# A change to a kernel

A Trainium2 kernel in Tile. Each change is traced through the code before it is run; then its result is given, and at the end why.

## The inputs

The reference program's inputs, by name, type and shape:

~~~text
L0_attn_x: float32 [4, 2048, 512]
L0_attn_mu_r: float32 [512]
L0_attn_mu_k: float32 [512]
L0_attn_mu_v: float32 [512]
L0_attn_wkv_w: float32 [512]
L0_attn_wkv_u: float32 [512]
L0_attn_Wr: float32 [512, 512]
L0_attn_Wk: float32 [512, 512]
L0_attn_Wv: float32 [512, 512]
L0_attn_Wo: float32 [512, 512]
L0_ffn_W1: float32 [2048, 512]
L0_ffn_W2: float32 [512, 2048]
L0_ffn_W3: float32 [2048, 512]
~~~

## The kernel

This version passes the check below.

~~~python
from contextlib import ExitStack
import concourse.bass as bass
import concourse.tile as tile
from concourse import mybir
from concourse.bass import ds, ts
from concourse._compat import with_exitstack
F32 = mybir.dt.float32
AF = mybir.ActivationFunctionType
ALU = mybir.AluOpType
PSUM = bass.MemoryType.PSUM
DRAM = bass.MemoryType.DRAM
P = 128
H = 512
TB = 2 * H
TP = TB // P
OFF = 4
EPS = 1e-5
PP0 = -1e38
class InOrder:
    def __init__(self, tc, engine):
        self.tc, self.engine = tc, engine
    def __getattr__(self, op):
        issue = getattr(self.engine, op)
        def ordered(*args, **kwargs):
            return self.tc.keep_in_program_order(issue(*args, **kwargs))
        return ordered
@with_exitstack
def tile_rwkv_attn_hadamard_ffn(
    ctx: ExitStack,
    tc: tile.TileContext,
    x: bass.AP,
    xT: bass.AP,
    vecs: bass.AP,
    wrT: bass.AP,
    wkT: bass.AP,
    wvT: bass.AP,
    woT: bass.AP,
    w1T: bass.AP,
    w2T: bass.AP,
    w3T: bass.AP,
    had: bass.AP,
    outT: bass.AP,
    n_batch: int,
):
    nc = tc.nc
    NT, C = x.shape
    F = w1T.shape[1]
    NB = C // P
    KH = NB // 2
    NF = F // P
    NR = (NF + NB) // 2
    n_blocks = NT // TB
    per_batch = n_blocks // n_batch
    pe, dve, act, pool, sp = (InOrder(tc, e) for e in (nc.tensor, nc.vector, nc.scalar, nc.gpsimd, nc.sync))
    const = ctx.enter_context(tc.tile_pool(name="const", bufs=1))
    ring_a = ctx.enter_context(tc.tile_pool(name="ring_a", bufs=3))
    ring_b = ctx.enter_context(tc.tile_pool(name="ring_b", bufs=2))
    small = ctx.enter_context(tc.tile_pool(name="small", bufs=2))
    ps = ctx.enter_context(tc.tile_pool(name="ps", bufs=1, space=PSUM))
    dram = ctx.enter_context(tc.tile_pool(name="dram", bufs=1, space=DRAM))
    up_w = dram.tile([NF, P, 7, KH, P], F32, name="up_w")
    fold_w = dram.tile([NF, P, C], F32, name="fold_w")
    down_w = dram.tile([P, NR, 7, KH, P], F32, name="down_w")
    stat_d = dram.tile([n_blocks, 2, TB], F32, name="stat_d")
    hid = const.tile([P, NF, TB], F32, name="hid")
    xnT = const.tile([P, NB, OFF + TB], F32, name="xnT")
    tf = const.tile([P, 4, KH, H], F32, name="tf")
    r_sb, k_sb, v_sb = (const.tile([P, NB, TB], F32, name=n) for n in ("r_sb", "k_sb", "v_sb"))
    sa, sb = (const.tile([P, OFF + TB], F32, name=n) for n in ("sa", "sb"))
    e1b, e1 = (const.tile([P, TB], F32, name=n) for n in ("e1b", "e1"))
    banks = [ps.tile([P, H], F32, name=f"bank{b}") for b in range(8)]
    turn = [0]
    def bank():
        turn[0] += 1
        return banks[(turn[0] - 1) % 8]
    x_tok = k_sb.rearrange("p b t -> p (b t)").rearrange("p (t c) -> p t c", c=C)
    spread = v_sb[:, 0:2, :]
    stage = [v_sb[:, 2 + s // 2, ts(s % 2, H)] for s in range(4)]
    u2_of = [e1b[:, ts(g, H)] for g in range(KH)]
    x22_of = [e1[:, ts(g, H)] for g in range(KH)]
    mix_of = {1: tf.rearrange("p f k t -> p (f k t)").rearrange("p (b t) -> p b t", t=TB)}
    mix_of[2], mix_of[0] = hid[:, NF // 2 : NF // 2 + NB, :], hid[:, NF // 2 + NB : NF, :]
    vec = const.tile([P, 5, NB], F32, name="vec")
    omm = const.tile([P, 3, NB], F32, name="omm")
    weff = const.tile([P, NB], F32, name="weff")
    had_sb = const.tile([P, P], F32, name="had_sb")
    neg_half = const.tile([P, TP], F32, name="neg_half")
    carry = const.tile([P, NB, 3], F32, name="carry")
    def load_tokens(i):
        sp.dma_start(out=x_tok, in_=x[ds(i * TB, TB), :].rearrange("(p t) c -> p t c", p=P))
    def load_channels(i):
        sp.dma_start(out=xnT[:, :, OFF : OFF + TB], in_=xT[:, ds(i * TB, TB)].rearrange("(b p) t -> p b t", p=P))
    def statistics(i):
        st = small.tile([P, TP, nc.vector.BN_STATS_DIM], F32, tag="st", name=f"st_{i}")
        mv = small.tile([P, TP, nc.vector.BN_AGGR_DIM], F32, tag="mv", name=f"mv_{i}")
        rs = small.tile([P, 2, TP], F32, tag="rs", name=f"rs_{i}")
        for t in range(TP):
            dve.bn_stats(out=st[:, t, :], in_=x_tok[:, t, :])
        for t in range(TP):
            dve.bn_aggr(out=mv[:, t, :], in_=st[:, t, :])
        dve.tensor_scalar(rs[:, 0, :], mv[:, :, 1], EPS, None, ALU.add)
        pool.tensor_tensor(rs[:, 0, :], rs[:, 0, :], neg_half, ALU.pow)
        dve.scalar_tensor_tensor(rs[:, 1, :], mv[:, :, 0], -1.0, rs[:, 0, :], ALU.mult, ALU.mult)
        sp.dma_start(out=stat_d[i].rearrange("s (p t) -> p s t", p=P), in_=rs)
        sp.dma_start(out=spread, in_=stat_d[i].unsqueeze(0).to_broadcast([P, 2, TB]))
    def token_before(i):
        if i % per_batch == 0:
            dve.memset(xnT[:, :, OFF - 1 : OFF], 0.0)
        else:
            dve.tensor_copy(xnT[:, :, OFF - 1 : OFF], xnT[:, :, OFF + TB - 1 : OFF + TB])
    def normalize():
        for b in range(NB):
            eng = dve if b < KH else pool
            for s, op in ((0, ALU.mult), (1, ALU.add)):
                xb = xnT[:, b, OFF : OFF + TB]
                eng.tensor_tensor(xb, xb, spread[:, s, :], op)
    def mixed(kind):
        m = mix_of[kind]
        for b in range(NB):
            act.activation(m[:, b, :], xnT[:, b, OFF - 1 : OFF - 1 + TB], AF.Copy, scale=omm[:, kind, b : b + 1])
            dve.scalar_tensor_tensor(
                m[:, b, :], xnT[:, b, OFF : OFF + TB], vec[:, kind, b : b + 1], m[:, b, :], ALU.mult, ALU.add
            )
    def load_square(i, kind):
        t = ring_b.tile([P, NB, C], F32, tag="b", name=f"w_{i}_{kind}")
        sp.dma_start(out=t, in_=(wrT, wkT, wvT)[kind].rearrange("(b p) h -> p b h", p=P))
        return t
    def projected(kind, w, h, half):
        pt = bank()
        for b in range(NB):
            pe.matmul(
                pt, lhsT=w[:, b, ts(h, P)], rhs=mix_of[kind][:, b, ts(half, H)], start=(b == 0), stop=(b == NB - 1)
            )
        dst = (r_sb, k_sb, v_sb)[kind][:, h, ts(half, H)]
        if kind == 0:
            act.activation(dst, pt, AF.Tanh, scale=0.5)
        else:
            act.copy(dst, pt)
    def wkv(h):
        w_h, u_h = weff[:, h : h + 1], vec[:, 4, h : h + 1]
        r, k, v = r_sb[:, h, :], k_sb[:, h, :], v_sb[:, h, :]
        a0, a1, b0, b1 = sa[:, OFF - 1 : OFF - 1 + TB], sa[:, OFF : OFF + TB], sb[:, OFF - 1 : OFF - 1 + TB], sb[:, OFF : OFF + TB]
        first_a, first_b, last_a, last_b = a0[:, 0:1], b0[:, 0:1], a1[:, TB - 1 : TB], b1[:, TB - 1 : TB]
        tt, stt, scan, copy = dve.tensor_tensor, dve.scalar_tensor_tensor, dve.tensor_tensor_scan, dve.tensor_copy
        cy = [carry[:, h, n : n + 1] for n in range(3)]
        def exp(t):
            act.activation(t, t, AF.Exp)
        copy(first_a, cy[0])
        scan(a1, w_h.to_broadcast([P, TB]), k, first_a, ALU.add, ALU.max)
        tt(b1, k, a1, ALU.subtract)
        yield
        stt(e1b, a0, w_h, a1, ALU.add, ALU.subtract)
        stt(e1, k, u_h, a0, ALU.add, ALU.max)
        stt(k, k, u_h, e1, ALU.add, ALU.subtract)
        tt(e1, a0, e1, ALU.subtract)
        copy(cy[0], last_a)
        yield
        exp(b1)
        exp(e1b)
        yield
        copy(first_a, cy[1])
        tt(a1, b1, v, ALU.mult)
        scan(a1, e1b, a1, first_a, ALU.mult, ALU.add)
        copy(cy[1], last_a)
        yield
        exp(k)
        exp(e1)
        yield
        copy(first_b, cy[2])
        scan(b1, e1b, b1, first_b, ALU.mult, ALU.add)
        copy(cy[2], last_b)
        tt(v, k, v, ALU.mult)
        yield
        num, den = e1, e1b
        tt(den, e1, b0, ALU.mult)
        tt(den, den, k, ALU.add)
        dve.reciprocal(den[:, 0:H], den[:, 0:H])
        yield
        dve.reciprocal(den[:, H:TB], den[:, H:TB])
        yield
        tt(num, e1, a0, ALU.mult)
        tt(num, num, v, ALU.add)
        stt(r, r, 1.0, num, ALU.add, ALU.mult)
        stt(r, r, 0.5, den, ALU.mult, ALU.mult)
        yield
    def half_of(kh, half):
        return xnT[:, kh * KH : (kh + 1) * KH, OFF + half * H : OFF + (half + 1) * H]
    b11, b12, b21, b22 = half_of(0, 0), half_of(0, 1), half_of(1, 0), half_of(1, 1)
    t1, t2, t3, t4 = (tf[:, n] for n in range(4))
    def token_forms():
        sub = ALU.subtract
        pool.tensor_tensor(t1, b12, b11, sub)
        pool.tensor_tensor(t2, b22, t1, sub)
        pool.tensor_tensor(t3, b22, b12, sub)
        pool.tensor_tensor(t4, b21, t2, sub)
    def seven_forms(t):
        sub = ALU.subtract
        pool.tensor_tensor(t[:, 4], t[:, 6], t[:, 3], ALU.add)
        pool.tensor_tensor(t[:, 5], t[:, 4], t[:, 0], sub)
        pool.tensor_tensor(t[:, 2], t[:, 1], t[:, 5], sub)
        pool.tensor_tensor(t[:, 6], t[:, 0], t[:, 6], sub)
    def load_forms(i, j):
        t = ring_a.tile([P, 7, KH, P], F32, tag="a", name=f"up_{i}_{j}")
        if i:
            sp.dma_start(out=t, in_=up_w[j])
            return t
        for n, w, kh in ((0, w1T, 0), (1, w1T, 1), (6, w3T, 0), (3, w3T, 1)):
            src = w[kh * KH * P : (kh + 1) * KH * P, ts(j, P)]
            sp.dma_start(out=t[:, n], in_=src.rearrange("(b p) h -> p b h", p=P))
        seven_forms(t)
        return t
    def up(i, j, w, tail, step):
        if i == 0:
            sp.dma_start(out=up_w[j], in_=w)
        def product(pt, form, right, start):
            for b in range(KH):
                pe.matmul(
                    pt, lhsT=w[:, form, b, :], rhs=right[:, b, :], start=start and b == 0, stop=b == KH - 1,
                    skip_group_check=True,
                )
        h0, h1 = hid[:, j, 0:H], hid[:, j, H:TB]
        s5 = small.tile([P, H], F32, tag="s5", name=f"s5_{i}_{j}")
        pa, pf, pb, pc, pd = (bank() for _ in range(5))
        product(pa, 0, b11, True)
        act.copy(pb, pa)
        product(pf, 4, t1, True)
        act.copy(s5, pf)
        product(pb, 5, t2, False)
        act.copy(pc, pb)
        for f in tail:
            f()
        product(pa, 1, b21, False)
        act.activation(h0, pa, AF.Tanh, scale=0.5)
        product(pb, 6, t3, False)
        act.copy(pd, pb)
        dve.scalar_tensor_tensor(h0, h0, 1.0, pa, ALU.add, ALU.mult)
        step()
        dve.tensor_tensor(pb, pb, s5, ALU.add)
        product(pc, 2, b22, False)
        dve.tensor_tensor(pc, pc, s5, ALU.add)
        product(pd, 3, t4, False)
        step()
        return (
            lambda: act.activation(h1, pc, AF.Tanh, scale=0.5),
            lambda: dve.tensor_tensor(h0, h0, pd, ALU.mult),
            lambda: dve.scalar_tensor_tensor(h1, h1, 1.0, pc, ALU.add, ALU.mult),
            lambda: dve.tensor_tensor(h1, h1, pb, ALU.mult),
        )
    Q = C // 2
    fold_area = hid[:, 3:8, :].rearrange("p a t -> p (a t)")[:, 0 : (NF + 2) * Q].rearrange("p (s q) -> p s q", q=Q)
    def fold_load(q):
        sp.dma_start(out=fold_area[:, 0:NF, :], in_=w2T[:, ts(q, Q)].rearrange("(j p) c -> p j c", p=P))
    def fold_butterflies():
        cur, spare = list(range(NF)), [NF, NF + 1]
        s = 1
        while s < NF:
            for a in range(NF):
                if a & s:
                    continue
                b = a | s
                d = spare.pop(0)
                xa, xb = fold_area[:, cur[a], :], fold_area[:, cur[b], :]
                dve.tensor_tensor(fold_area[:, d, :], xa, xb, ALU.subtract)
                dve.tensor_tensor(xa, xa, xb, ALU.add)
                spare.append(cur[b])
                cur[b] = d
            s *= 2
        return cur
    def fold_products(q, cur):
        for n in range(NF // 2 + 1):
            pair = fold_area[:, 2 * n : 2 * n + 2, :].rearrange("p s q -> p (s q)")
            pt = bank()
            pe.matmul(pt, lhsT=had_sb, rhs=pair, start=True, stop=True)
            act.mul(pair, pt, 0.5 / float(F) ** 0.5)
        for j in range(NF):
            sp.dma_start(out=fold_w[j, :, ts(q, Q)], in_=fold_area[:, cur[j], :])
    def down_forms(n):
        t = ring_b.tile([P, 8, KH, P], F32, tag="b", name=f"df_{n}")
        for kh in range(2):
            if n < NF // 2:
                src = fold_w[kh * (NF // 2) + n]
            else:
                src = woT[ts(kh * KH + n - NF // 2, P), :]
            src = src.rearrange("p (m g c) -> p m g c", m=2, c=P)
            for mh, form in ((0, (0, 1)[kh]), (1, (6, 3)[kh])):
                sp.dma_start(out=t[:, form], in_=src[:, mh])
        seven_forms(t)
        sp.dma_start(out=down_w[:, n], in_=t[:, 0:7])
    def load_down(i, form):
        t = ring_b.tile([P, NR, KH, P], F32, tag="b", name=f"dw_{i}_{form}")
        sp.dma_start(out=t, in_=down_w[:, :, form])
        return t
    def rows(kh, half):
        n = NF // 2
        pieces = [hid[:, kh * n + 2 * a : kh * n + 2 * a + 2, ts(half, H)] for a in range(n // 2)]
        return pieces + [r_sb[:, kh * KH : (kh + 1) * KH, ts(half, H)]]
    def down(i, w_first, between, w_after):
        y11, y12, y21, y22 = rows(0, 0), rows(0, 1), rows(1, 0), rows(1, 1)
        w = {0: w_first}
        order = (0, 1, 4, 2, 5, 6, 3)
        def product(form, pts, right, start, then):
            k = order.index(form)
            w[k + 1] = load_down(i, order[k + 1]) if k < 6 else w_after()
            for g in range(KH):
                for n in range(NR):
                    pe.matmul(
                        pts[g], lhsT=w[k][:, n, g, :], rhs=right[n // 2][:, n % 2, :],
                        start=start and n == 0, stop=n == NR - 1, skip_group_check=True,
                    )
                then(g)
        def difference(out, x0, x1):
            for o, p0, p1 in zip(out, x0, x1):
                dve.tensor_tensor(o, p0, p1, ALU.subtract)
        def at(mh, g, half):
            return ts(mh * KH + g, P), ds(i * TB + half * H, H)
        def residual(slot, mh, g, half):
            c, t = at(mh, g, half)
            sp.dma_start(out=slot, in_=xT[c, t])
        def store(slot, mh, g, half):
            c, t = at(mh, g, half)
            sp.dma_start(out=outT[c, t], in_=slot)
        add = dve.tensor_tensor
        pa, pb, pc = ([bank() for _ in range(KH)] for _ in range(3))
        s5 = [small.tile([P, H], F32, tag="s5", name=f"s5_{i}_d{g}") for g in range(KH)]
        for g in range(KH):
            residual(stage[g], 0, g, 0)
        product(0, pa, y11, True, lambda g: act.copy(pb[g], pa[g]))
        difference(y11, y12, y11)
        next(between)
        def c11(g):
            add(stage[g], pa[g], stage[g], ALU.add)
            store(stage[g], 0, g, 0)
            residual(stage[2 + g], 0, g, 1)
            residual(x22_of[g], 1, g, 1)
        product(1, pa, y21, False, c11)
        product(4, pc, y11, True, lambda g: act.copy(s5[g], pc[g]))
        difference(y12, y22, y12)
        for g in range(KH):
            add(x22_of[g], x22_of[g], s5[g], ALU.add)
        next(between)
        product(2, pc, y22, False, lambda g: None)
        difference(y22, y22, y11)
        def u2(g):
            act.copy(u2_of[g], pb[g])
        product(5, pb, y22, False, u2)
        difference(y21, y21, y22)
        for g in range(KH):
            add(u2_of[g], u2_of[g], stage[2 + g], ALU.add)
            add(stage[2 + g], pc[g], u2_of[g], ALU.add)
            store(stage[2 + g], 0, g, 1)
            residual(stage[g], 1, g, 0)
        next(between)
        def c22(g):
            add(x22_of[g], pb[g], x22_of[g], ALU.add)
            store(x22_of[g], 1, g, 1)
        product(6, pb, y12, False, c22)
        def c21(g):
            add(stage[g], pb[g], stage[g], ALU.add)
            store(stage[g], 1, g, 0)
        product(3, pb, y21, False, c21)
        return w[7]
    load_tokens(0)
    load_channels(0)
    sp.dma_start(out=vec, in_=vecs.rearrange("p (v c) -> p v c", v=5))
    sp.dma_start(out=had_sb, in_=had)
    w_next = load_square(0, 1)
    pool.memset(neg_half, -0.5)
    statistics(0)
    dve.tensor_scalar(omm, vec[:, 0:3, :], -1.0, 1.0, ALU.mult, ALU.add)
    act.activation(weff, vec[:, 3, :], AF.Exp)
    dve.tensor_scalar(weff, weff, -1.0, None, ALU.mult)
    token_before(0)
    normalize()
    mixed(1)
    fold_load(0)
    for i in range(n_blocks):
        last = i + 1 == n_blocks
        if i % per_batch == 0:
            dve.memset(carry[:, :, 0:1], PP0)
            dve.memset(carry[:, :, 1:3], 0.0)
        pieces = (None for h in range(NB) for _ in wkv(h))
        def step():
            next(pieces, None)
        if i == 0:
            mixed(2)
            mixed(0)
            folded = fold_butterflies()
        for kind, after in ((1, 2), (2, 0), (0, None)):
            w = w_next
            if after is not None:
                w_next = load_square(i, after)
                if i:
                    mixed(after)
            if kind == 2:
                token_forms()
            for n in range(2 * NB):
                projected(kind, w, n // 2, n % 2)
                if i and kind == 2 and n in (2, 5):
                    step()
                if i and kind == 0 and n in (1, 4, 7):
                    step()
                if i == 0 and kind == 0 and n == 3:
                    fold_products(0, folded)
        forms = [load_forms(i, 0), load_forms(i, 1)]
        tail = ()
        for j in range(NF):
            if j + 2 < NF:
                forms.append(load_forms(i, j + 2))
            if i == 0 and j == 0:
                fold_load(1)
                folded = fold_butterflies()
            if i == 0 and j == 2:
                for f in tail:
                    f()
                tail = ()
                fold_products(1, folded)
            if i == 0 and 3 <= j < 3 + NR:
                down_forms(j - 3)
            if j == NF - 2:
                w_next = load_down(i, 0)
            tail = up(i, j, forms[j], tail, step)
        for f in tail:
            f()
        for _ in pieces:
            pass
        def next_tokens():
            if not last:
                token_before(i + 1)
                load_channels(i + 1)
                statistics(i + 1)
            yield
            if not last:
                normalize()
            yield
            if not last:
                mixed(1)
            yield
        if not last:
            load_tokens(i + 1)
        w_next = down(i, w_next, next_tokens(), lambda: None if last else load_square(i + 1, 1))
def kernel(**inputs):
    import numpy as np
    import concourse.bacc as bacc
    from concourse.bass_utils import run_bass_kernel_spmd
    a = {n.split("_", 1)[1]: np.asarray(v) for n, v in inputs.items()}
    x = a["attn_x"]
    B, T, C = x.shape
    vecs = np.stack([a["attn_" + n] for n in ("mu_r", "mu_k", "mu_v", "wkv_w", "wkv_u")])
    vecs = vecs.reshape(5, C // P, P).transpose(2, 0, 1).reshape(P, 5 * (C // P))
    had = np.ones((1, 1), np.float32)
    while had.shape[0] < P:
        had = np.block([[had, had], [had, -had]])
    arrays = {
        "x": x.reshape(B * T, C),
        "xT": x.reshape(B * T, C).T,
        "vecs": vecs,
        "wrT": a["attn_Wr"].T,
        "wkT": a["attn_Wk"].T,
        "wvT": a["attn_Wv"].T,
        "woT": a["attn_Wo"].T,
        "w1T": a["ffn_W1"].T,
        "w2T": a["ffn_W2"].T,
        "w3T": a["ffn_W3"].T,
        "had": had,
    }
    arrays = {n: np.ascontiguousarray(v) for n, v in arrays.items()}
    nc = bacc.Bacc("TRN2", target_bir_lowering=False, num_devices=1)
    args = {
        n: nc.dram_tensor(n, v.shape, mybir.dt.from_np(v.dtype), kind="ExternalInput").ap() for n, v in arrays.items()
    }
    out = nc.dram_tensor("out", (C, B * T), F32, kind="ExternalOutput").ap()
    with tile.TileContext(nc) as tc:
        tile_rwkv_attn_hadamard_ffn(tc, **args, outT=out, n_batch=B)
    r = run_bass_kernel_spmd(nc, [arrays], core_ids=[0])
    return r.results[0]["out"].T.reshape(B, T, C)
~~~

## The check

Each version is built for the chip and then run in the instruction-level simulator with its race detector on. The run must end, and the outputs must be finite and agree with the reference within bounds. A version can fail by a data race, a semaphore race, a deadlock, NaN or inf, wrong values, a read of memory that it has not written, or a refusal by the build. The simulator fills memory that was never written with NaN and refuses most reads of bytes that still belong to an earlier tile. Tile gives a tile its slot at its first write; tiles of one tag take their slots in the order in which the code first writes them, while other ready work may be reordered; a deadlock over slots is found when the kernel is built.

## Change 1, to the kernel above

~~~diff
--- before.py
+++ after.py
@@ -31,20 +31,17 @@
     x: bass.AP,
     xT: bass.AP,
     vecs: bass.AP,
-    wrT: bass.AP,
-    wkT: bass.AP,
-    wvT: bass.AP,
-    woT: bass.AP,
-    w1T: bass.AP,
-    w2T: bass.AP,
-    w3T: bass.AP,
+    wrkv: bass.AP,
+    wup: bass.AP,
+    w2: bass.AP,
+    wo: bass.AP,
     had: bass.AP,
     outT: bass.AP,
     n_batch: int,
 ):
     nc = tc.nc
     NT, C = x.shape
-    F = w1T.shape[1]
+    F = wup.shape[0] * P
     NB = C // P
     KH = NB // 2
     NF = F // P
@@ -59,8 +56,7 @@
     ps = ctx.enter_context(tc.tile_pool(name="ps", bufs=1, space=PSUM))
     dram = ctx.enter_context(tc.tile_pool(name="dram", bufs=1, space=DRAM))
     up_w = dram.tile([NF, P, 7, KH, P], F32, name="up_w")
-    fold_w = dram.tile([NF, P, C], F32, name="fold_w")
-    down_w = dram.tile([P, NR, 7, KH, P], F32, name="down_w")
+    down_w = dram.tile([7, P, NR, KH, P], F32, name="down_w")
     stat_d = dram.tile([n_blocks, 2, TB], F32, name="stat_d")
     hid = const.tile([P, NF, TB], F32, name="hid")
     xnT = const.tile([P, NB, OFF + TB], F32, name="xnT")
@@ -79,51 +75,54 @@
     u2_of = [e1b[:, ts(g, H)] for g in range(KH)]
     x22_of = [e1[:, ts(g, H)] for g in range(KH)]
     mix_of = {1: tf.rearrange("p f k t -> p (f k t)").rearrange("p (b t) -> p b t", t=TB)}
-    mix_of[2], mix_of[0] = hid[:, NF // 2 : NF // 2 + NB, :], hid[:, NF // 2 + NB : NF, :]
+    mix_of[2], mix_of[0] = hid[:, 0:NB, :], hid[:, NB : 2 * NB, :]
     vec = const.tile([P, 5, NB], F32, name="vec")
     omm = const.tile([P, 3, NB], F32, name="omm")
     weff = const.tile([P, NB], F32, name="weff")
     had_sb = const.tile([P, P], F32, name="had_sb")
     neg_half = const.tile([P, TP], F32, name="neg_half")
     carry = const.tile([P, NB, 3], F32, name="carry")
-    def load_tokens(i):
-        sp.dma_start(out=x_tok, in_=x[ds(i * TB, TB), :].rearrange("(p t) c -> p t c", p=P))
-    def load_channels(i):
-        sp.dma_start(out=xnT[:, :, OFF : OFF + TB], in_=xT[:, ds(i * TB, TB)].rearrange("(b p) t -> p b t", p=P))
-    def statistics(i):
-        st = small.tile([P, TP, nc.vector.BN_STATS_DIM], F32, tag="st", name=f"st_{i}")
-        mv = small.tile([P, TP, nc.vector.BN_AGGR_DIM], F32, tag="mv", name=f"mv_{i}")
-        rs = small.tile([P, 2, TP], F32, tag="rs", name=f"rs_{i}")
-        for t in range(TP):
-            dve.bn_stats(out=st[:, t, :], in_=x_tok[:, t, :])
-        for t in range(TP):
+    def load_tokens(i, t0=0, n=TB):
+        dst = x_tok[:, t0 // P : (t0 + n) // P, :]
+        sp.dma_start(out=dst, in_=x[ds(i * TB + t0, n), :].rearrange("(p t) c -> p t c", p=P))
+    def load_channels(i, t0=0, n=TB):
+        dst = xnT[:, :, OFF + t0 : OFF + t0 + n]
+        sp.dma_start(out=dst, in_=xT[:, ds(i * TB + t0, n)].rearrange("(b p) t -> p b t", p=P))
+    def statistics(i, t0=0, n=TB):
+        m, key = n // P, f"{i}_{t0}"
+        st = small.tile([P, TP, nc.vector.BN_STATS_DIM], F32, tag="st", name=f"st_{key}")
+        mv = small.tile([P, TP, nc.vector.BN_AGGR_DIM], F32, tag="mv", name=f"mv_{key}")
+        rs = small.tile([P, 2, TP], F32, tag="rs", name=f"rs_{key}")
+        for t in range(m):
+            dve.bn_stats(out=st[:, t, :], in_=x_tok[:, t0 // P + t, :])
+        for t in range(m):
             dve.bn_aggr(out=mv[:, t, :], in_=st[:, t, :])
-        dve.tensor_scalar(rs[:, 0, :], mv[:, :, 1], EPS, None, ALU.add)
-        pool.tensor_tensor(rs[:, 0, :], rs[:, 0, :], neg_half, ALU.pow)
-        dve.scalar_tensor_tensor(rs[:, 1, :], mv[:, :, 0], -1.0, rs[:, 0, :], ALU.mult, ALU.mult)
-        sp.dma_start(out=stat_d[i].rearrange("s (p t) -> p s t", p=P), in_=rs)
-        sp.dma_start(out=spread, in_=stat_d[i].unsqueeze(0).to_broadcast([P, 2, TB]))
+        dve.tensor_scalar(rs[:, 0, 0:m], mv[:, 0:m, 1], EPS, None, ALU.add)
+        pool.tensor_tensor(rs[:, 0, 0:m], rs[:, 0, 0:m], neg_half[:, 0:m], ALU.pow)
+        dve.scalar_tensor_tensor(rs[:, 1, 0:m], mv[:, 0:m, 0], -1.0, rs[:, 0, 0:m], ALU.mult, ALU.mult)
+        far = stat_d[i, :, t0 : t0 + n]
+        sp.dma_start(out=far.rearrange("s (p t) -> p s t", p=P), in_=rs[:, :, 0:m])
+        sp.dma_start(out=spread[:, :, t0 : t0 + n], in_=far.unsqueeze(0).to_broadcast([P, 2, n]))
     def token_before(i):
         if i % per_batch == 0:
             dve.memset(xnT[:, :, OFF - 1 : OFF], 0.0)
         else:
             dve.tensor_copy(xnT[:, :, OFF - 1 : OFF], xnT[:, :, OFF + TB - 1 : OFF + TB])
-    def normalize():
+    def normalize(t0=0, n=TB):
         for b in range(NB):
             eng = dve if b < KH else pool
             for s, op in ((0, ALU.mult), (1, ALU.add)):
-                xb = xnT[:, b, OFF : OFF + TB]
-                eng.tensor_tensor(xb, xb, spread[:, s, :], op)
-    def mixed(kind):
-        m = mix_of[kind]
+                xb = xnT[:, b, OFF + t0 : OFF + t0 + n]
+                eng.tensor_tensor(xb, xb, spread[:, s, t0 : t0 + n], op)
+    def mixed(kind, t0=0, n=TB):
         for b in range(NB):
-            act.activation(m[:, b, :], xnT[:, b, OFF - 1 : OFF - 1 + TB], AF.Copy, scale=omm[:, kind, b : b + 1])
-            dve.scalar_tensor_tensor(
-                m[:, b, :], xnT[:, b, OFF : OFF + TB], vec[:, kind, b : b + 1], m[:, b, :], ALU.mult, ALU.add
-            )
+            m = mix_of[kind][:, b, t0 : t0 + n]
+            here, before = (xnT[:, b, OFF - d + t0 : OFF - d + t0 + n] for d in (0, 1))
+            act.activation(m, before, AF.Copy, scale=omm[:, kind, b : b + 1])
+            dve.scalar_tensor_tensor(m, here, vec[:, kind, b : b + 1], m, ALU.mult, ALU.add)
     def load_square(i, kind):
         t = ring_b.tile([P, NB, C], F32, tag="b", name=f"w_{i}_{kind}")
-        sp.dma_start(out=t, in_=(wrT, wkT, wvT)[kind].rearrange("(b p) h -> p b h", p=P))
+        sp.dma_start(out=t, in_=wrkv[kind])
         return t
     def projected(kind, w, h, half):
         pt = bank()
@@ -193,21 +192,21 @@
         pool.tensor_tensor(t2, b22, t1, sub)
         pool.tensor_tensor(t3, b22, b12, sub)
         pool.tensor_tensor(t4, b21, t2, sub)
-    def seven_forms(t):
+    def seven_forms(t, a11, a12, a22, a21):
         sub = ALU.subtract
-        pool.tensor_tensor(t[:, 4], t[:, 6], t[:, 3], ALU.add)
-        pool.tensor_tensor(t[:, 5], t[:, 4], t[:, 0], sub)
-        pool.tensor_tensor(t[:, 2], t[:, 1], t[:, 5], sub)
-        pool.tensor_tensor(t[:, 6], t[:, 0], t[:, 6], sub)
+        pool.tensor_tensor(t[1], a21, a22, ALU.add)
+        pool.tensor_tensor(t[2], t[1], a11, sub)
+        pool.tensor_tensor(t[3], a12, t[2], sub)
+        pool.tensor_tensor(t[0], a11, a21, sub)
+    def forms_in(t):
+        seven_forms([t[:, n] for n in range(3, 7)], *(t[:, n] for n in range(4)))
     def load_forms(i, j):
         t = ring_a.tile([P, 7, KH, P], F32, tag="a", name=f"up_{i}_{j}")
         if i:
             sp.dma_start(out=t, in_=up_w[j])
-            return t
-        for n, w, kh in ((0, w1T, 0), (1, w1T, 1), (6, w3T, 0), (3, w3T, 1)):
-            src = w[kh * KH * P : (kh + 1) * KH * P, ts(j, P)]
-            sp.dma_start(out=t[:, n], in_=src.rearrange("(b p) h -> p b h", p=P))
-        seven_forms(t)
+        else:
+            sp.dma_start(out=t[:, 0:4], in_=wup[j])
+            forms_in(t)
         return t
     def up(i, j, w, tail, step):
         if i == 0:
@@ -231,14 +230,14 @@
             f()
         product(pa, 1, b21, False)
         act.activation(h0, pa, AF.Tanh, scale=0.5)
-        product(pb, 6, t3, False)
+        product(pb, 3, t3, False)
         act.copy(pd, pb)
         dve.scalar_tensor_tensor(h0, h0, 1.0, pa, ALU.add, ALU.mult)
         step()
         dve.tensor_tensor(pb, pb, s5, ALU.add)
-        product(pc, 2, b22, False)
+        product(pc, 6, b22, False)
         dve.tensor_tensor(pc, pc, s5, ALU.add)
-        product(pd, 3, t4, False)
+        product(pd, 2, t4, False)
         step()
         return (
             lambda: act.activation(h1, pc, AF.Tanh, scale=0.5),
@@ -246,61 +245,63 @@
             lambda: dve.scalar_tensor_tensor(h1, h1, 1.0, pc, ALU.add, ALU.mult),
             lambda: dve.tensor_tensor(h1, h1, pb, ALU.mult),
         )
-    Q = C // 2
-    fold_area = hid[:, 3:8, :].rearrange("p a t -> p (a t)")[:, 0 : (NF + 2) * Q].rearrange("p (s q) -> p s q", q=Q)
-    def fold_load(q):
-        sp.dma_start(out=fold_area[:, 0:NF, :], in_=w2T[:, ts(q, Q)].rearrange("(j p) c -> p j c", p=P))
+    NP = NF // 2
+    fold = [hid[:, NP + n, :] for n in range(NP)]
+    def fold_load(n, m):
+        for a in range(n, m):
+            sp.dma_start(out=fold[a].rearrange("p (k c) -> p k c", c=C), in_=w2[:, a])
+    def fold_products(n, m):
+        for a in range(n, m):
+            for k in range(2):
+                part = fold[a][:, ts(k, C)]
+                pt = bank()
+                pe.matmul(pt, lhsT=had_sb, rhs=part, start=True, stop=True)
+                act.mul(part, pt, 0.5 / float(F) ** 0.5)
     def fold_butterflies():
-        cur, spare = list(range(NF)), [NF, NF + 1]
+        at, spare = list(fold), e1
         s = 1
-        while s < NF:
-            for a in range(NF):
+        while s < NP:
+            for a in range(NP):
                 if a & s:
                     continue
-                b = a | s
-                d = spare.pop(0)
-                xa, xb = fold_area[:, cur[a], :], fold_area[:, cur[b], :]
-                dve.tensor_tensor(fold_area[:, d, :], xa, xb, ALU.subtract)
+                xa, xb = at[a], at[a | s]
+                dve.tensor_tensor(spare, xa, xb, ALU.subtract)
                 dve.tensor_tensor(xa, xa, xb, ALU.add)
-                spare.append(cur[b])
-                cur[b] = d
+                at[a | s], spare = spare, xb
             s *= 2
-        return cur
-    def fold_products(q, cur):
-        for n in range(NF // 2 + 1):
-            pair = fold_area[:, 2 * n : 2 * n + 2, :].rearrange("p s q -> p (s q)")
-            pt = bank()
-            pe.matmul(pt, lhsT=had_sb, rhs=pair, start=True, stop=True)
-            act.mul(pair, pt, 0.5 / float(F) ** 0.5)
-        for j in range(NF):
-            sp.dma_start(out=fold_w[j, :, ts(q, Q)], in_=fold_area[:, cur[j], :])
-    def down_forms(n):
-        t = ring_b.tile([P, 8, KH, P], F32, tag="b", name=f"df_{n}")
-        for kh in range(2):
-            if n < NF // 2:
-                src = fold_w[kh * (NF // 2) + n]
-            else:
-                src = woT[ts(kh * KH + n - NF // 2, P), :]
-            src = src.rearrange("p (m g c) -> p m g c", m=2, c=P)
-            for mh, form in ((0, (0, 1)[kh]), (1, (6, 3)[kh])):
-                sp.dma_start(out=t[:, form], in_=src[:, mh])
-        seven_forms(t)
-        sp.dma_start(out=down_w[:, n], in_=t[:, 0:7])
+        for a in range(NP):
+            x0, x1 = at[a][:, 0:C], at[a][:, C : 2 * C]
+            dve.tensor_tensor(spare[:, 0:C], x0, x1, ALU.add)
+            dve.tensor_tensor(spare[:, C : 2 * C], x0, x1, ALU.subtract)
+            at[a], spare = spare, at[a]
+        return at
+    def down_forms(n, at):
+        t = ring_b.tile([P, 7, KH, P], F32, tag="b", name=f"df_{n}")
+        far = down_w[:, :, n].rearrange("f p k c -> p f k c")
+        if n < NP:
+            a = at[n].rearrange("p (k m g c) -> p k m g c", k=2, m=2, c=P)
+            seven_forms([t[:, f] for f in range(4)], a[:, 0, 0], a[:, 1, 0], a[:, 1, 1], a[:, 0, 1])
+            sp.dma_start(out=far[:, 0], in_=a[:, 0, 0])
+            sp.dma_start(out=far[:, 1:3], in_=a[:, 1])
+            sp.dma_start(out=far[:, 3:7], in_=t[:, 0:4])
+        else:
+            sp.dma_start(out=t[:, 0:4], in_=wo[n - NP])
+            forms_in(t)
+            sp.dma_start(out=far, in_=t)
     def load_down(i, form):
         t = ring_b.tile([P, NR, KH, P], F32, tag="b", name=f"dw_{i}_{form}")
-        sp.dma_start(out=t, in_=down_w[:, :, form])
+        sp.dma_start(out=t, in_=down_w[form])
         return t
     def rows(kh, half):
         n = NF // 2
         pieces = [hid[:, kh * n + 2 * a : kh * n + 2 * a + 2, ts(half, H)] for a in range(n // 2)]
         return pieces + [r_sb[:, kh * KH : (kh + 1) * KH, ts(half, H)]]
-    def down(i, w_first, between, w_after):
+    order = (0, 1, 4, 6, 5, 3, 2)
+    def down(i, w, between, w_after):
         y11, y12, y21, y22 = rows(0, 0), rows(0, 1), rows(1, 0), rows(1, 1)
-        w = {0: w_first}
-        order = (0, 1, 4, 2, 5, 6, 3)
-        def product(form, pts, right, start, then):
-            k = order.index(form)
-            w[k + 1] = load_down(i, order[k + 1]) if k < 6 else w_after()
+        def product(k, pts, right, start, then):
+            if k:
+                w.append(load_down(i, order[k + 1]) if k < 6 else w_after())
             for g in range(KH):
                 for n in range(NR):
                     pe.matmul(
@@ -333,16 +334,16 @@
             residual(stage[2 + g], 0, g, 1)
             residual(x22_of[g], 1, g, 1)
         product(1, pa, y21, False, c11)
-        product(4, pc, y11, True, lambda g: act.copy(s5[g], pc[g]))
+        product(2, pc, y11, True, lambda g: act.copy(s5[g], pc[g]))
         difference(y12, y22, y12)
         for g in range(KH):
             add(x22_of[g], x22_of[g], s5[g], ALU.add)
         next(between)
-        product(2, pc, y22, False, lambda g: None)
+        product(3, pc, y22, False, lambda g: None)
         difference(y22, y22, y11)
         def u2(g):
             act.copy(u2_of[g], pb[g])
-        product(5, pb, y22, False, u2)
+        product(4, pb, y22, False, u2)
         difference(y21, y21, y22)
         for g in range(KH):
             add(u2_of[g], u2_of[g], stage[2 + g], ALU.add)
@@ -353,26 +354,34 @@
         def c22(g):
             add(x22_of[g], pb[g], x22_of[g], ALU.add)
             store(x22_of[g], 1, g, 1)
-        product(6, pb, y12, False, c22)
+        product(5, pb, y12, False, c22)
         def c21(g):
             add(stage[g], pb[g], stage[g], ALU.add)
             store(stage[g], 1, g, 0)
-        product(3, pb, y21, False, c21)
+        product(6, pb, y21, False, c21)
         return w[7]
-    load_tokens(0)
-    load_channels(0)
+    load_tokens(0, 0, H)
+    sp.dma_start(out=had_sb, in_=had)
+    fold_load(0, 2)
+    load_channels(0, 0, H)
     sp.dma_start(out=vec, in_=vecs.rearrange("p (v c) -> p v c", v=5))
-    sp.dma_start(out=had_sb, in_=had)
+    load_tokens(0, H, H)
     w_next = load_square(0, 1)
     pool.memset(neg_half, -0.5)
-    statistics(0)
+    fold_products(0, 2)
+    statistics(0, 0, H)
+    load_channels(0, H, H)
     dve.tensor_scalar(omm, vec[:, 0:3, :], -1.0, 1.0, ALU.mult, ALU.add)
     act.activation(weff, vec[:, 3, :], AF.Exp)
+    token_before(0)
+    fold_load(2, 4)
+    statistics(0, H, H)
     dve.tensor_scalar(weff, weff, -1.0, None, ALU.mult)
-    token_before(0)
-    normalize()
-    mixed(1)
-    fold_load(0)
+    normalize(0, H)
+    mixed(1, 0, H)
+    fold_products(2, 4)
+    normalize(H, H)
+    mixed(1, H, H)
     for i in range(n_blocks):
         last = i + 1 == n_blocks
         if i % per_batch == 0:
@@ -381,43 +390,36 @@
         pieces = (None for h in range(NB) for _ in wkv(h))
         def step():
             next(pieces, None)
-        if i == 0:
-            mixed(2)
-            mixed(0)
-            folded = fold_butterflies()
         for kind, after in ((1, 2), (2, 0), (0, None)):
             w = w_next
             if after is not None:
                 w_next = load_square(i, after)
-                if i:
-                    mixed(after)
+                mixed(after)
             if kind == 2:
                 token_forms()
+                if i == 0:
+                    fold_load(4, NP)
             for n in range(2 * NB):
-                projected(kind, w, n // 2, n % 2)
+                if i == 0 and kind == 1:
+                    projected(kind, w, n % NB, n // NB)
+                else:
+                    projected(kind, w, n // 2, n % 2)
                 if i and kind == 2 and n in (2, 5):
                     step()
                 if i and kind == 0 and n in (1, 4, 7):
                     step()
-                if i == 0 and kind == 0 and n == 3:
-                    fold_products(0, folded)
-        forms = [load_forms(i, 0), load_forms(i, 1)]
+                if i == 0 and kind == 2 and n == 2:
+                    fold_products(4, NP)
+                    folded = fold_butterflies()
+        forms, w_down = [load_forms(i, 0), load_forms(i, 1)], []
         tail = ()
         for j in range(NF):
+            if i == 0 and j < NR:
+                down_forms(j, folded)
             if j + 2 < NF:
                 forms.append(load_forms(i, j + 2))
-            if i == 0 and j == 0:
-                fold_load(1)
-                folded = fold_butterflies()
-            if i == 0 and j == 2:
-                for f in tail:
-                    f()
-                tail = ()
-                fold_products(1, folded)
-            if i == 0 and 3 <= j < 3 + NR:
-                down_forms(j - 3)
-            if j == NF - 2:
-                w_next = load_down(i, 0)
+            if j >= NF - 2:
+                w_down.append(load_down(i, order[j - NF + 2]))
             tail = up(i, j, forms[j], tail, step)
         for f in tail:
             f()
@@ -437,7 +439,7 @@
             yield
         if not last:
             load_tokens(i + 1)
-        w_next = down(i, w_next, next_tokens(), lambda: None if last else load_square(i + 1, 1))
+        w_next = down(i, w_down, next_tokens(), lambda: None if last else load_square(i + 1, 1))
 def kernel(**inputs):
     import numpy as np
     import concourse.bacc as bacc
@@ -450,17 +452,24 @@
     had = np.ones((1, 1), np.float32)
     while had.shape[0] < P:
         had = np.block([[had, had], [had, -had]])
+    F, KH = a["ffn_W1"].shape[0], C // P // 2
+    def square(w):
+        return w.T.reshape(C // P, P, C).transpose(1, 0, 2)
+    def parts(w_t):
+        return w_t.reshape(2, KH, P, -1)
+    w1, w3 = (parts(a["ffn_" + n].T).reshape(2, KH, P, F // P, P) for n in ("W1", "W3"))
+    wup = np.stack([w1[0], w1[1], w3[1], w3[0]]).transpose(3, 2, 0, 1, 4)
+    w2 = a["ffn_W2"].T.reshape(2, F // P // 2, P, C).transpose(2, 1, 0, 3)
+    wo = parts(a["attn_Wo"].T).reshape(2, KH, P, 2, KH, P)
+    wo = np.stack([wo[0, :, :, 0], wo[1, :, :, 0], wo[1, :, :, 1], wo[0, :, :, 1]]).transpose(1, 2, 0, 3, 4)
     arrays = {
         "x": x.reshape(B * T, C),
         "xT": x.reshape(B * T, C).T,
         "vecs": vecs,
-        "wrT": a["attn_Wr"].T,
-        "wkT": a["attn_Wk"].T,
-        "wvT": a["attn_Wv"].T,
-        "woT": a["attn_Wo"].T,
-        "w1T": a["ffn_W1"].T,
-        "w2T": a["ffn_W2"].T,
-        "w3T": a["ffn_W3"].T,
+        "wrkv": np.stack([square(a["attn_" + n]) for n in ("Wr", "Wk", "Wv")]),
+        "wup": wup,
+        "w2": w2,
+        "wo": wo,
         "had": had,
     }
     arrays = {n: np.ascontiguousarray(v) for n, v in arrays.items()}
~~~

### Trace

1. The diff, hunk by hunk.
- Arguments: `wrkv`, `wup`, `w2`, `wo` replace seven weights, and F comes from `wup.shape[0] * P`.
- DRAM: `fold_w` goes, and `down_w` becomes [7, P, NR, KH, P].
- `mix_of[2]`, `mix_of[0]` move to hid slots 0:NB and NB:2*NB.
- Loads, statistics, normalize and mixed take (t0, n); the names of the st, mv, rs tiles get half-block keys.
- `seven_forms` gets explicit operands; form numbers are permuted in `up` and `order`.
- The fold uses eight hid slots plus `e1` as spare, with products before butterflies.
- `down_forms` reads the folded list `at`; `df` shrinks to 7 forms.
- `down` takes a list of two preloaded weights.
- Prologue and main loop are reordered; `down_forms(j, folded)` runs at j < NR.
- Host arrays are repacked.

2. Sizes. Viewing a 1024-element hid slot as `"p (k c) -> p k c", c=C` with k = 2 gives C = 512, so NB = 4 and KH = 2. The old `hid[:, NF // 2 + NB : NF, :]` had to hold NB slots, so NF = 16, NP = 8, NR = 10. No pool grows: `ring_b` is still set by `dw` at 10*2*128*4 = 10240 bytes, and `df` falls from 8192 to 7168. Space closes.

3. Half-block statistics. With t0 = 512, n = 512: m = 4, `x_tok[:, 4:8]` holds token 512 + 4p + t, and `far.rearrange("s (p t) -> p s t", p=P)` has t = 4, so the order agrees. The operations on `rs` and `mv` stop at 0:m, so no unwritten column is read. `neg_half` is memset before `statistics(0, 0, H)`. Closed.

4. Does `mixed(1, 0, H)` read a column not yet normalized? `before` covers OFF-1 to OFF+510 and `here` covers OFF to OFF+511. OFF-1 comes from the `memset` in `token_before(0)`; the rest from `normalize(0, H)`. The second half's first `before` column is OFF+511, already normalized. Closed.

5. `mix_of` in hid 0:8 against the fold in hid 8:16. `fold_load(0, 2)` and later loads touch slots 8 to 15 only. `mixed(2)` and `mixed(0)` write 0:8 before their projections, and `up(0)` writes hid[0] only after all projections in program order. Tile orders the overlaps. Closed.

6. Forms. Storage order in `load_forms` is a11, a12, a22, a21 at 0..3, then `t[0]=a11-a21` at 3, a21+a22 at 4, that minus a11 at 5, and a12 minus that at 6. The old numbering had a21 at 6 and a22 at 3. Old form 6 (a11-a21) is now 3, old 2 is now 6, old 3 is now 2; `up` and `order = (0, 1, 4, 6, 5, 3, 2)` follow that. In `down_forms`, `a[:, 1]` is (a12, a22), written to forms 1:3, and `t[:, 0:4]` goes to 3:7. Host packing: `wup` is (NF, P, 4, KH, P), `w2` (P, NP, 2, C), `wo` (KH, P, 4, KH, P). All match their reads.

7. The `down` list. `w_down` gets forms `order[0]`, `order[1]` at j = 14 and 15. `if k:` makes k = 1 append `order[2]` as w[2], and k = 6 append `w_after()` as w[7]. The two b slots free in program order: w[2] waits for product 0's matmuls, issued earlier. No cycle of slots.

8. Where do the folded blocks lie? `at, spare = list(fold), e1`; call the slots f0..f7 and `e1` E.
- s = 1: at = f0, E, f2, f1, f4, f3, f6, f5; spare f7.
- s = 2: at = f0, E, f7, f2, f4, f3, f1, f6; spare f5.
- s = 4: at = f0, E, f7, f2, f5, f4, f3, f1; spare f6.
- Last loop, `at[a], spare = spare, at[a]`: at[0] = f6 with spare f0; at[1] = f0 with spare E; at[2] = E with spare f7; then f7, f2, f5, f4, f3.
So `at[2]` is `e1`. The other seven are hid slots 8 to 15, read by j = 7, before `up` writes hid[8].

9. Does anything write `e1` before `down_forms(2, folded)`? It runs at the top of j = 2, after `up(0, 0)` and `up(0, 1)`. At i = 0 the projection loops take no step (`if i and kind == 2`), so the first steps come in `up(0, 0)`, which calls `step()` twice. The first runs wkv(0) to its first yield: copy, scan, `tt(b1, ...)`. The second runs
`stt(e1, k, u_h, a0, ALU.add, ALU.max)` and `tt(e1, a0, e1, ALU.subtract)`.
Both write all of `e1`. `e1` is a plain const tile, so Tile orders these accesses as written: butterfly write, wkv write, then the form read. No race arises and no byte is unwritten; the folded block 2 is simply gone.

10. What does `down_forms(2)` then read? After four steps (two in each of up(0), up(1)), `exp(e1)`, which belongs to the fifth piece, has not run. So `e1` holds a0 - max(k + u, a0). In column 0, `copy(first_a, cy[0])` gave a0 = PP0 = -1e38, thus e1[:, 0] is about -1e38 on all 128 partitions; other columns are ordinary. Column 0 is a[:, 0, 0] at g = 0, c = 0, the a11 part. Form 0 gets -1e38, form 3 a11 - a21 = -1e38, form 5 +1e38, form 6 -1e38, all still finite in `down_w`.

11. In `down`, channel 0's product sums 1e38 times 128 hidden values from one hid block. fp32 ends near 3.4e38, so a sum of hidden values above about 3.4 in magnitude gives inf. Hidden entries are 2*silu(a)*b of layer-normalized inputs; with entries of a few tenths, some of the 1024 tokens pass that bound. `pa[0]` then holds inf. Input scales are not printed; very small weights would leave finite values near 1e37, still wrong.

12. Weighing. Steps 3 to 7 close. The loss of `at[2]` is certain on every schedule, because program order puts the wkv write before the read. Build and ordering show no earlier fault. The forecast is overflow to inf or NaN from the -1e38 column, with finite but wrong values as the alternative.

Verdict before the run: it produces NaN or inf (chance of passing: 3 in 100).

### Result

The version produced NaN or inf.

~~~text
NonfiniteError: unnamed has 422 nonfinite elements, 0.6439208984375%
~~~

## Trying a fix

Steps 8 to 10 found it: `at[2]` ends in `e1`, which `wkv` overwrites before `down_forms(2, folded)`. The resulting -1e38 column likely yields the 422 nonfinite elements, 0.6439208984375%. A repair must leave `e1` spare; visiting index 1, its holder, last does so without another buffer.

~~~diff
--- before.py
+++ after.py
@@ -270,5 +270,5 @@
                 at[a | s], spare = spare, xb
             s *= 2
-        for a in range(NP):
+        for a in (*range(2, NP), 0, 1):
             x0, x1 = at[a][:, 0:C], at[a][:, C : 2 * C]
             dve.tensor_tensor(spare[:, 0:C], x0, x1, ALU.add)
~~~

The last loop starts with `e1` at index 1 and f6 spare. Visiting 2 to 7, 0, then 1 puts the blocks in f6, f7, f2, f5, f4, f3, f1, f0 and frees `e1`. Each input is still read before its slot is reused, and all eight hid slots are read by j = 7, before `up` writes hid[8]. Space and arithmetic stay the same. The remaining risk is a packing or ordering error that the nonfinite values hid. Chance of passing: 92 in 100.

The patched version passed the check.

The pass confirms that keeping the folded blocks out of `e1` is enough under this check; the patched version was not run on a chip. It cures the fault and takes back no part of the change: only the order in which the last loop visits the blocks differs. "A repair must leave `e1` spare" is too narrow: forming the block held in `e1` at j = 0, before the first `step()`, would also keep it.

## Why change 1 failed

A result left in a shared work tile has to be read, in program order, before that tile's usual user writes it. Tile orders the overlapping accesses as written, so it raises no race and saves no value. The rule comes from the code. A chip would lose the block too (not run). The earlier kernel kept its spares inside `fold_area` and stored the folded blocks to `fold_w`, so no block rested in a tile of `wkv`.

The trace in hindsight. Steps 8, 9 and 10 decided it and hold: recounting the rotation gives f6, f0, E, f7, f2, f5, f4, f3, four steps precede j = 2, and the fifth piece holds `exp(e1)`. The sizes recount too: NF = 16, NR = 10, 10240 and 7168 bytes. Step 11 rested on a guess about input scales, "with entries of a few tenths"; the nonfinite result bears out the overflow. The alternative in step 12, finite but wrong values, is ruled out. No second fault showed, and the patched version's pass bears out steps 3 to 7 within that check.

To carry over. When a buffer rotation lends a shared work tile as a spare, follow the rotation to its end to see which result rests in that tile, and check in program order that it is read before the tile's usual user writes it.
